# A change to a kernel

A Trainium2 kernel in raw Bass. Each change is traced through the code before it is run; then its result is given, and at the end why.

## The inputs

From the reference program:

~~~python
kernel_name = 'mk_gnn_preln_d2_gnn_r64_a2e471'
~~~

The reference program's inputs, by name, type and shape:

~~~text
x: float32 [100000, 128]
src: int32 [50000]
dst: int32 [50000]
edge_attr_20: float32 [50000, 20]
edge_weight: float32 [50000]
L0_gnn_W_l: float32 [128, 128]
L0_gnn_b_l: float32 [128]
L0_gnn_W_r: float32 [128, 128]
L0_gnn_b_r: float32 [128]
L0_gnn_att: float32 [4, 32]
L0_gnn_bias: float32 [128]
L1_gnn_W_in2f: float32 [128, 128]
L1_gnn_Wf1: float32 [20, 128]
L1_gnn_bf1: float32 [128]
L1_gnn_Wf2: float32 [128, 128]
L1_gnn_bf2: float32 [128]
L1_gnn_Wo1: float32 [128, 128]
L1_gnn_bo1: float32 [128]
L1_gnn_Wo2: float32 [128, 128]
L1_gnn_bo2: float32 [128]
~~~

## The kernel

This version passes the check below. Parts that the changes do not touch are left out, as marked.

~~~python
from contextlib import ExitStack
import concourse.bass as bass
from concourse import mybir
P = 128
F = 128
HEADS = 4
HC = F // HEADS
TILES = 4
C = TILES * P
J = 16
GROUP = J * P
QUADS = J // 4
J_ACT = J - 2
DST_ACT = 0
RX = 4
RN = 2
EPS = 1e-5
SLOPE = 0.2
SKIP = 1 << 20
EARLY = (1, 1)
ALU = mybir.AluOpType
ACT = mybir.ActivationFunctionType
F32 = mybir.dt.float32
BF16 = mybir.dt.bfloat16
I32 = mybir.dt.int32
def turn(k, u):
    return k + u // 2 + 1
def gnn(nc, x, src, dst, edge_attr, edge_weight, W_l, b_l, W_r, b_r, att, bias,
        W_in, Wf1, bf1, Wf2, bf2, Wo1, bo1, Wo2, bo2, out):
    N = x.shape[0]
    E = src.shape[0]
    RBF = edge_attr.shape[1]
    NC = -(-E // C)
    NC += NC % 2
    NG = -(-N // GROUP)
    FULL = E // C
    REST = E - FULL * C
    assert NG == NC // 2
    assert REST and NC == FULL + 1 and NC <= P and NC >= 6 and NG >= 4
    x1_dram = nc.dram_tensor("x1_dram", (N, F), F32).ap()
    x1_end_dram = nc.dram_tensor("x1_end_dram", (NC, P, TILES * F), F32).ap()
    sum_dram = nc.dram_tensor("sum_dram", (N + C, F), F32).ap()
    goes_dram = nc.dram_tensor("goes_dram", (NC, C), BF16).ap()
    src_dram = nc.dram_tensor("src_dram", (NC, C), F32).ap()
    keep_dram = nc.dram_tensor("keep_dram", (NC, C), BF16).ap()
    weight_dram = nc.dram_tensor("weight_dram", (NC, C), F32).ap()
    attr_dram = nc.dram_tensor("attr_dram", (NC * C, RBF), F32).ap()
    with ExitStack() as ctx:
        def sb(name, shape, dt=F32):
            return ctx.enter_context(nc.sbuf_tensor(name, shape, dt))
        def two(name, shape, dt=F32):
            return [sb(f"{name}{i}", shape, dt) for i in range(2)]
        def sem(name):
            return ctx.enter_context(nc.semaphore(name))
        def sems(name, n=2):
            return [sem(f"{name}{i}") for i in range(n)]
        bank = [ctx.enter_context(nc.psum_tensor(f"bank{i}", [P, 512], F32)) for i in range(8)]
# ... lines 58 to 75 left out
        ones3 = sb("ones3", [3, 512], BF16)
        index = sb("index", [P, 12 * NC], I32)
        columns = sb("columns", [P, 8 * NC])
        dump = sb("dump", [P, TILES])
# ... lines 80 to 83 left out
        def ring(name, n):
            return [sb(f"{name}{i}", [P, J * F]) for i in range(n)]
# ... lines 86 to 89 left out
        with ExitStack() as place:
            def at(name, shape, dt=F32):
                return place.enter_context(nc.sbuf_tensor(name, shape, dt))
# ... lines 93 to 101 left out
            def at2(name, shape, dt=F32):
                return [at(f"{name}{i}", shape, dt) for i in range(2)]
# ... lines 104 to 131 left out
        a_xd = two("a_xd", [P, TILES * F])
        a_ns = sb("a_ns", [P, TILES * F])
        a_nd = sb("a_nd", [P, TILES * F])
# ... lines 135 to 160 left out
        def stat(name, n, rings):
            return [{"six": sb(f"{name}_six{i}", [P, n, 6]),
                     "sum": sb(f"{name}_sum{i}", [P, n]),
                     "dif": sb(f"{name}_dif{i}", [P, n]),
                     "sq": sb(f"{name}_sq{i}", [P, n]),
                     "sq2": sb(f"{name}_sq2{i}", [P, n]),
                     "var": sb(f"{name}_var{i}", [P, n]),
                     "log": sb(f"{name}_log{i}", [P, n]),
                     "rstd": sb(f"{name}_rstd{i}", [P, n]),
                     "shift": sb(f"{name}_shift{i}", [P, n])}
                    for i in range(rings)]
        stat_d = stat("stat_d", J, 2)
        stat_e = stat("stat_e", 2 * TILES, 2)
        gidx = [sb(f"gidx{i}", [P, 8], I32) for i in range(2)]
        sidx = [sb(f"sidx{i}", [P, 4], I32) for i in range(2)]
# ... lines 176 to 221 left out
        N_CONST = 17
        N_RAW = 9
        in_slot = [len(range(i, NG, RN)) for i in range(RN)]
        HALF = NC // 2
        bound = N - 1
        ROUNDS = (NG - 1 - RX) // RX
        def early(s):
            return EARLY[s] * F
        def late(s):
            return 16 * (TILES - EARLY[1 - s])
        def node_rows(a, g):
            start = g * GROUP if not isinstance(g, int) or g < NG - 1 else N - GROUP
            return a[bass.ds(start, GROUP), :].rearrange("(p j) f -> p (j f)", p=P)
        block = ctx.enter_context(nc.Block())
        @block.sync
        def _(sp):
            def const(tile, a):
                sp.dma_start(tile, a).then_inc(load_const, 16)
# ... lines 240 to 252 left out
            def by_chunk(i, r0, r1, a):
                sp.dma_start(raw[r0:r1, i, :], a.rearrange("(r c) -> r c", c=C)).then_inc(load_raw, 16)
            def part(i, r, c0, a):
                sp.dma_start(raw[r:r + 1, i, c0:c0 + a.shape[0]], a.rearrange("(o c) -> o c", o=1)).then_inc(load_raw, 16)
# ... lines 257 to 281 left out
            def load(g, slot):
                sp.dma_start(d_x[slot][:, :], node_rows(x, g)).then_inc(xd_loaded[slot], 16)
            def store(g, slot):
                sp.wait_ge(d_x1_ready, QUADS * g + QUADS)
                sp.dma_start(node_rows(x1_dram, g), d_x1[slot % RN][:, :]).then_inc(x1_stored[slot % RN], 16)
            with sp.Fori(0, ROUNDS) as m:
                for i in range(RX):
                    store(m * RX + i, i)
                    load(m * RX + i + RX, i)
            for g in range(ROUNDS * RX, NG):
                if g == NG - 1:
                    sp.wait_ge(x1_stored[(g - 1) % RN], 16 * in_slot[(g - 1) % RN])
                store(g, g % RX)
                if g + RX < NG:
                    load(g + RX, g % RX)
            sp.wait_ge(store_setup, 96)
            sp.wait_ge(index_ready, 3)
            sum_flat = sum_dram.rearrange("n f -> (n f)")
            def clear(k):
                if isinstance(k, int) and k == NG - 1:
                    sp.dma_start(sum_flat[k * GROUP * F:(N + C) * F].rearrange("(p m) -> p m", p=P), zero[:, :]).then_inc(cleared, 16)
                else:
                    sp.dma_start(sum_flat[bass.ds(k * GROUP * F, GROUP * F)].rearrange("(p m) -> p m", p=P),
                                 zero[:, 0:J * F]).then_inc(cleared, 16)
            def load_gidx(k, u):
                s = u % 2
                sp.dma_start(gidx[s][:, :], index[:, bass.ds(12 * (2 * k + u), 8)]).then_inc(gidx_loaded[s], 16)
            def step_a(k, u, t0, gather=True, keep=True, end=True):
                s = u % 2
                if gather:
                    sp.wait_ge(src_gathered[s], 64 * turn(k, u))
                    sp.wait_ge(dst_gathered[s], 64 * turn(k, u))
                    load_gidx(k, u + 2)
                if keep:
                    if t0 >= 2:
                        sp.wait_ge(sum_scan, 2 * k + u - 1)
                    sp.dma_start(a_keep[s][:, :], keep_dram[bass.ds(2 * k + u, 1), :].broadcast_to([P, C])).then_inc(keep_loaded[s], 16)
                if end and t0 >= 3:
                    if t0 >= 5:
                        sp.wait_ge(early_scattered[1 - s], 16 * EARLY[1 - s] * turn(k, u - 5))
                        sp.sem_inc(sync_step, 1)
                    sp.dma_start(sidx[1 - s][:, :], index[:, bass.ds(12 * (2 * k + u - 3) + 8, 4)]).then_inc(sidx_ld[1 - s], 16)
                    sp.wait_ge(x1_ready, 2 * k + u - 2)
                    sp.dma_start(x1_end_dram[bass.ds(2 * k + u - 3, 1), :, :].rearrange("o p f -> (o p) f"),
                                 a_x1[1 - s][:, :]).then_inc(end_stored[1 - s], 16)
            load_gidx(0, 0)
            load_gidx(0, 1)
            for u in range(4):
                step_a(0, u, u)
                if u % 2:
                    clear(u // 2)
            with sp.Fori(2, HALF - 1) as k:
                for u in range(2):
                    step_a(k, u, 4 + u)
                clear(k)
            for u in range(5):
                step_a(HALF - 1, u, 4 + u, gather=False, keep=u < 2)
            clear(HALF - 1)
            for s in range(2):
                sp.wait_ge(end_stored[s], 16 * HALF)
                sp.wait_ge(early_scattered[s], 16 * EARLY[s] * HALF)
            sp.wait_ge(index_ready, 4)
            def load_rows_b(k, u, t0):
                s = u % 2
                t = 2 * k + u
                if t0 >= 2:
                    sp.wait_ge(b_xo_ready, t - 1)
                    sp.sem_inc(sync_step, 1)
                    sp.wait_ge(b_norm, t - 1)
                    sp.sem_inc(sync_step, 1)
                sp.dma_start(b_x[s][:, :], x1_end_dram[bass.ds(NC - 1 - t, 1), :, :].rearrange("o p f -> (o p) f")).then_inc(b_x_ld[s], 16)
                if t0 >= 2:
                    sp.wait_ge(x1_scattered[s], late(s) * turn(k, u - 2))
                    sp.sem_inc(sync_step, 1)
                sp.dma_start(sidx[s][:, :], index[:, bass.ds(12 * (NC - 1 - t) + 8, 4)]).then_inc(sidx_ld[s], 16)
                if t0 >= 2:
                    sp.wait_ge(b_fa_turned, t - 1)
                    sp.sem_inc(sync_step, 1)
                sp.dma_start(b_fa[s][:, :], attr_dram[bass.ds((NC - 1 - t) * C, C), :].rearrange("(p j) r -> p (j r)", p=P)).then_inc(b_fa_ld[s], 16)
            def step_b(k, u, t0, ahead=True):
                s = u % 2
# ... lines 363 to 365 left out
                if t0 >= 2:
                    sp.wait_ge(b_msg_ready, t - 1)
                    sp.sem_inc(sync_step, 1)
                sp.dma_start(b_goes[s][:, :], goes_dram[bass.ds(NC - 1 - t, 1), :].broadcast_to([P, C])).then_inc(b_goes_ld[s], 16)
                sp.dma_start(b_w[s][:, :], weight_dram[bass.ds(NC - 1 - t, 1), :].broadcast_to([P, C])).then_inc(b_w_ld[s], 16)
                if t0 >= 2:
                    sp.wait_ge(b_at_ready, t - 1)
                    sp.sem_inc(sync_step, 1)
                sp.dma_start(b_src[s][:, :], src_dram[bass.ds(NC - 1 - t, 1), :].broadcast_to([P, C])).then_inc(b_src_ld[s], 16)
                sp.dma_start(b_col[s][:, :], columns[:, bass.ds(8 * (NC - 1 - t), 8)]).then_inc(b_col_ld[s], 16)
            load_rows_b(0, 0, 0)
            for u in range(4):
                step_b(0, u, u)
            with sp.Fori(2, HALF - 1) as k:
                for u in range(2):
                    step_b(k, u, 4 + u)
# ... lines 382 to 385 left out
            def load_sums(g, slot):
                sp.dma_start(f_sums[slot][:, :], node_rows(sum_dram, g)).then_inc(f_sum_ld[slot], 16)
            def load_x1(g, slot):
                sp.dma_start(d_x[slot][:, :], node_rows(x1_dram, g)).then_inc(f_x1_ld[slot], 16)
            def step_f(g, slot, more=True):
                if more or g + RX < NG:
                    sp.wait_ge(f_turned, QUADS * g + QUADS)
                    load_sums(g + RX, slot)
                if more or g + RX - 1 < NG:
                    load_x1(g + RX - 1, (slot - 1) % RX)
                sp.wait_ge(f_out, QUADS * g + QUADS)
                sp.dma_start(node_rows(out, g), d_x1[slot % RN][:, :]).then_inc(out_stored[slot % RN], 16)
# ... lines 398 to 400 left out
            for g in range(RX):
                load_sums(g, g)
                if 0 < g < RX - 1:
                    load_x1(g, g)
            with sp.Fori(0, ROUNDS) as m:
                for i in range(RX):
                    step_f(m * RX + i, i)
# ... lines 408 to 414 left out
        def _(pool):
# ... lines 416 to 432 left out
            def gathers(k, u, t0):
                s = u % 2
                pool.wait_ge(gidx_loaded[s], 16 * turn(k, u))
                if t0 >= 2:
                    pool.wait_ge(norm_src, 2 * k + u - 1)
                pool.sem_inc(pool_step, 1)
                for j in range(TILES):
                    pool.indirect_dma_start(a_xs[s][:, j * F:(j + 1) * F], None, x,
                                            bass.IndirectOffsetOnAxis(ap=gidx[s][:, j:j + 1], axis=0)).then_inc(src_gathered[s], 16)
                if t0 >= 2:
                    pool.wait_ge(base_ready, 2 * k + u - 1)
                    pool.sem_inc(pool_step, 1)
                for j in range(TILES):
                    pool.indirect_dma_start(a_xd[s][:, j * F:(j + 1) * F], None, x,
                                            bass.IndirectOffsetOnAxis(ap=gidx[s][:, 4 + j:5 + j], axis=0)).then_inc(dst_gathered[s], 16)
            def early_scatters(k, u):
                s = u % 2
                pool.wait_ge(sidx_ld[s], 16 * turn(k, u))
                pool.wait_ge(early_ready, 2 * k + u + 1)
                pool.sem_inc(pool_step, 1)
                for j in range(EARLY[s]):
                    pool.indirect_dma_start(x1_dram, bass.IndirectOffsetOnAxis(ap=sidx[s][:, j:j + 1], axis=0),
                                            a_xo[s][:, j * F:(j + 1) * F], None,
                                            bounds_check=bound, oob_is_err=False).then_inc(early_scattered[s], 16)
            for i in range(RN):
                pool.wait_ge(x1_stored[i], 16 * in_slot[i])
# ... lines 459 to 467 left out
            def scatters(k, u):
                s = u % 2
                pool.wait_ge(sidx_ld[s], 16 * (turn(k, u) + HALF))
                pool.wait_ge(b_xo_ready, 2 * k + u + 1)
                pool.sem_inc(pool_step, 1)
                for j in range(EARLY[1 - s], TILES):
                    pool.indirect_dma_start(x1_dram, bass.IndirectOffsetOnAxis(ap=sidx[s][:, j:j + 1], axis=0),
                                            b_xo[s][:, j * F:(j + 1) * F], None,
                                            bounds_check=bound, oob_is_err=False).then_inc(x1_scattered[s], 16)
            def adds(k, u, first=False):
                s = u % 2
                pool.wait_ge(b_at_ready, 2 * k + u + 1)
                pool.wait_ge(b_sum_ready, 2 * k + u + 1)
                if not first:
                    pool.wait_ge(added[1 - s], 64 * turn(k, u - 1))
                pool.sem_inc(pool_step, 1)
                for j in range(TILES):
                    pool.indirect_dma_start(sum_dram, bass.IndirectOffsetOnAxis(ap=b_at[s][:, j:j + 1], axis=0),
                                            b_sum[s][:, j * F:(j + 1) * F], None, compute_op=ALU.add).then_inc(added[s], 16)
            for u in range(4):
                scatters(0, u)
# ... lines 489 to 494 left out
            for u in range(2):
                adds(HALF, u - 2)
        def statistics(dve, st, n, six_done, sumdif_done, sq_done, var_done, at, count):
            dve.wait_ge(six_done, count)
            dve.tensor_tensor(st["sum"][:, 0:n], st["six"][:, 0:n, 1], st["six"][:, 0:n, 4], ALU.add)
            dve.tensor_tensor(st["sq"][:, 0:n], st["six"][:, 0:n, 2], st["six"][:, 0:n, 5], ALU.add)
            dve.tensor_tensor(st["dif"][:, 0:n], st["six"][:, 0:n, 1], st["six"][:, 0:n, 4], ALU.subtract).then_inc(sumdif_done, 1)
            dve.wait_ge(sumdif_done, count)
            dve.scalar_tensor_tensor(out=st["sq2"][:, 0:n], in0=st["dif"][:, 0:n], scalar=F / 4.0, in1=st["dif"][:, 0:n],
                                     op0=ALU.mult, op1=ALU.mult).then_inc(sq_done, 1)
            dve.wait_ge(sq_done, count)
            dve.tensor_tensor(st["var"][:, 0:n], st["sq"][:, 0:n], st["sq2"][:, 0:n], ALU.add).then_inc(var_done, 1)
        def inverse_deviation(act, st, n, var_done, log_done, rstd_done, count):
            act.wait_ge(var_done, count)
            act.activation(st["log"][:, 0:n], st["var"][:, 0:n], ACT.Ln, scale=1.0 / F, bias=EPS).then_inc(log_done, 1)
            act.wait_ge(log_done, count)
            act.activation(st["rstd"][:, 0:n], st["log"][:, 0:n], ACT.Exp, scale=-0.5).then_inc(rstd_done, 1)
        def shifts(dve, st, n, rstd_done, shift_done, count):
            dve.wait_ge(rstd_done, count)
            dve.scalar_tensor_tensor(out=st["shift"][:, 0:n], in0=st["sum"][:, 0:n], scalar=-0.5, in1=st["rstd"][:, 0:n],
                                     op0=ALU.mult, op1=ALU.mult).then_inc(shift_done, 1)
        ONE = slice(0, 1)
        @block.vector
        def _(dve):
            n_setup = [0]
            def link(ins):
                n_setup[0] += 1
                ins.then_inc(setup, 1)
                dve.wait_ge(setup, n_setup[0])
# ... lines 524 to 529 left out
            dve.scalar_tensor_tensor(out=scatter_f[:, :], in0=goes_f[:, :], scalar=float(SKIP), in1=rawf[:, 1, :],
                                     op0=ALU.mult, op1=ALU.add).then_inc(keep_ready, 1)
            dve.tensor_copy(goes_b[:, :], goes_f[:, :]).then_inc(keep_ready, 1)
            dve.memset(ones[:, :], 1.0)
# ... lines 534 to 543 left out
            dve.tensor_scalar(att_lin[:, :], heads[:, :], cols[:, 0:1], SLOPE, ALU.mult, ALU.mult)
            dve.tensor_tensor(cols[:, 3:4], cols[:, 1:2], cols[:, 2:3], ALU.add).then_inc(weights_ready, 1)
            dve.tensor_scalar(bo1_all[:, :], ident[:, :], 0.0, cols[:, 5:6], ALU.mult, ALU.add)
            dve.tensor_scalar(cols[:, 6:7], cols[:, 5:6], -1.0, None, ALU.mult).then_inc(weights_ready, 1)
            dve.wait_ge(index_turned, 4)
            for j in range(TILES):
# ... lines 550 to 573 left out
            for j in range(TILES):
                last = dve.tensor_scalar(columns[:, :].rearrange("p (c i) -> p i c", i=8)[:, 4 + j, :],
                                         columns[:, :].rearrange("p (c i) -> p i c", i=8)[:, j, :],
                                         -1.0, dump[:, j:j + 1], ALU.mult, ALU.add)
            last.then_inc(index_ready, 1)
            def sums_d(g, slot, m, half):
                if half == 0:
                    dve.wait_ge(xd_loaded[slot], 16 * (m + 1))
                for j in range(half * J // 2, (half + 1) * J // 2):
                    last = dve.bn_stats(stat_d[slot % 2]["six"][:, j, :], d_x[slot][:, j * F:(j + 1) * F])
                if half:
                    last.then_inc(d_six, 1)
            def x1_d(g, slot, m, q):
                dve.wait_ge(d_mm, QUADS * g + q + 1)
                if q == 0 and not (isinstance(g, int) and g < RN):
                    dve.wait_ge(x1_stored[slot % RN], 16 * (RX // RN * m + slot // RN))
                dve.tensor_tensor(d_x1[slot % RN][:, q * 512:(q + 1) * 512], bank[2 + q % 2][:, :],
                                  d_x[slot][:, q * 512:(q + 1) * 512], ALU.add).then_inc(d_x1_ready, 1)
            def statistics_d(g, slot):
                if not (isinstance(g, int) and g < 2):
                    dve.wait_ge(d_norm_act, QUADS * (g - 1))
                    dve.wait_ge(d_norm_dve, g - 1)
                statistics(dve, stat_d[slot % 2], J, d_six, d_sumdif, d_sq, d_var, g, g + 1)
            def step_d(g, slot, m, front=True, back=True, back2=True, ahead=True):
# ... lines 598 to 600 left out
                if front:
                    st = stat_d[slot % 2]
                    shifts(dve, st, J, d_rstd, d_shift, g + 1)
                if back2:
                    x1_d(g - 2, *before2, 3)
                if front:
                    dve.wait_ge(d_shift, g + 1)
                    if not (isinstance(g, int) and g < RN):
                        dve.wait_ge(d_turned, QUADS * (g - 1))
                    for j in range(J_ACT, J):
                        last = dve.tensor_scalar(d_n[slot % RN][:, j * F:(j + 1) * F], d_x[slot][:, j * F:(j + 1) * F],
                                                 st["rstd"][:, j:j + 1], st["shift"][:, j:j + 1], ALU.mult, ALU.add)
                    last.then_inc(d_norm_dve, 1)
                if ahead:
# ... lines 615 to 622 left out
                    statistics_d(g + 1, after[0])
                if back:
                    x1_d(g - 1, *before, 2)
            sums_d(0, 0, 0, 0)
            sums_d(0, 0, 0, 1)
            statistics_d(0, 0)
            for g in range(RX):
                step_d(g, g, 0, back=g > 0, back2=g > 1)
            with dve.Fori(1, 1 + ROUNDS) as m:
                for i in range(RX):
                    step_d(m * RX + i, i, m)
            for g in range((1 + ROUNDS) * RX, NG + 1):
                step_d(g, g % RX, g // RX, front=g < NG, ahead=g < NG - 1)
            x1_d(NG - 1, (NG - 1) % RX, (NG - 1) // RX, 3)
            def sums_a(k, u):
                s = u % 2
                st = stat_e[s]
                dve.wait_ge(src_gathered[s], 64 * turn(k, u))
                for j in range(TILES):
                    dve.bn_stats(st["six"][:, j, :], a_xs[s][:, j * F:(j + 1) * F])
                dve.wait_ge(dst_gathered[s], 64 * turn(k, u))
                for j in range(TILES):
                    last = dve.bn_stats(st["six"][:, TILES + j, :], a_xd[s][:, j * F:(j + 1) * F])
                last.then_inc(six, 1)
            def norms_a(k, u, t0):
                s = u % 2
                t = 2 * k + u
                st = stat_e[s]
                if t0 >= 1:
                    dve.wait_ge(turned_dst, t)
                dve.wait_ge(shift, t + 1)
                for j in range(DST_ACT, TILES):
                    last = dve.tensor_scalar(a_nd[:, j * F:(j + 1) * F], a_xd[s][:, j * F:(j + 1) * F],
                                             st["rstd"][:, TILES + j:TILES + j + 1], st["shift"][:, TILES + j:TILES + j + 1],
                                             ALU.mult, ALU.add)
                last.then_inc(norm_dst, 1)
            def step_a(k, u, t0, ahead=True, front=True, mid=True, back=True):
                s = u % 2
                t = 2 * k + u
                o = 1 - s
                if mid:
                    dve.wait_ge(score_mm, t)
                    dve.wait_ge(keep_loaded[o], 16 * turn(k, u - 1))
                    if t0 == 1:
                        dve.memset(a_max[o][:, 0:1], 0.0).then_inc(max_carry, 1)
                        first = 0.0
                    else:
                        dve.tensor_copy(a_max[o][:, 0:1], a_max[s][:, C:C + 1]).then_inc(max_carry, 1)
                        first = a_max[s][:, C:C + 1]
                    dve.tensor_tensor_scan(a_max[o][:, 1:C + 1], a_keep[o][:, :], bank[5][:, :], first,
                                           ALU.mult, ALU.max).then_inc(max_scan, 1)
                    dve.wait_ge(max_carry, t)
                    dve.wait_ge(max_scan, t)
                    dve.tensor_tensor(a_d1[:, :], a_max[o][:, 0:C], a_max[o][:, 1:C + 1], ALU.subtract).then_inc(dif_decay, 1)
                    dve.tensor_tensor(a_d2[:, :], bank[5][:, :], a_max[o][:, 1:C + 1], ALU.subtract).then_inc(dif_score, 1)
                if back:
                    dve.wait_ge(out_turned, t - 1)
                    if t0 >= 4:
                        dve.wait_ge(end_stored[s], 16 * turn(k, u - 4))
                    dve.tensor_tensor(a_x1[s][:, :], bank[7][:, :], a_base[s][:, :], ALU.add).then_inc(x1_ready, 1)
                if ahead:
                    sums_a(k, u + 1)
                if back:
                    dve.wait_ge(x1_ready, t - 1)
                    if t0 >= 4:
                        dve.wait_ge(early_scattered[s], 16 * EARLY[s] * turn(k, u - 4))
                    dve.tensor_tensor(a_xo[s][:, 0:early(s)], a_x1[s][:, 0:early(s)], bo_row[:, 0:early(s)], ALU.add).then_inc(early_ready, 1)
                if front:
                    dve.wait_ge(base_mm, t + 1)
                    if back:
                        dve.wait_ge(x1_ready, t - 1)
                    dve.tensor_tensor(a_base[s][:, :], bank[6][:, :], a_xd[s][:, :], ALU.add).then_inc(base_ready, 1)
                if ahead:
                    statistics(dve, stat_e[o], 2 * TILES, six, sumdif, sq, var, t + 1, t + 2)
                if mid:
                    dve.wait_ge(exp_decay, t)
                    dve.scalar_tensor_tensor(out=a_dec[:, :], in0=a_decay[:, :], scalar=1.0, in1=a_keep[o][:, :],
                                             op0=ALU.min, op1=ALU.mult).then_inc(decay, 1)
                if ahead:
                    shifts(dve, stat_e[o], 2 * TILES, rstd, shift, t + 2)
                if mid:
                    dve.wait_ge(exp_score, t)
                    dve.wait_ge(decay, t)
                    dve.tensor_tensor_scan(a_den[o][:, :], a_dec[:, :], a_p[:, :], 0.0 if t0 == 1 else a_den[s][:, C - 1:C],
                                           ALU.mult, ALU.add).then_inc(den_scan, 1)
                    dve.tensor_tensor(a_pv[:, :], a_p[:, :], a_v[o][:, :], ALU.mult).then_inc(weighted, 1)
                    dve.wait_ge(den_scan, t)
                    dve.wait_ge(exp_self, t)
                    dve.tensor_tensor(a_all[:, :], a_den[o][:, :], a_ps[:, :], ALU.add).then_inc(den_all, 1)
                if mid:
                    dve.wait_ge(weighted, t)
                    dve.tensor_tensor_scan(a_sum[o][:, :], a_dec[:, :], a_pv[:, :], 0.0 if t0 == 1 else a_sum[s][:, C - 1:C],
                                           ALU.mult, ALU.add).then_inc(sum_scan, 1)
                if ahead:
                    norms_a(k, u + 1, t0 + 1)
                if mid:
                    dve.wait_ge(den_rec, t)
                    dve.wait_ge(sum_scan, t)
                    dve.tensor_tensor(a_o[o][:, :], a_sum[o][:, :], a_rec[:, :], ALU.mult).then_inc(att_out, 1)
            sums_a(0, 0)
            statistics(dve, stat_e[0], 2 * TILES, six, sumdif, sq, var, 0, 1)
            shifts(dve, stat_e[0], 2 * TILES, rstd, shift, 1)
            norms_a(0, 0, 0)
            for u in range(4):
                step_a(0, u, u, mid=u >= 1, back=u >= 2)
            with dve.Fori(2, HALF - 1) as k:
                for u in range(2):
                    step_a(k, u, 4 + u)
            step_a(HALF - 1, 0, 4)
            step_a(HALF - 1, 1, 5, ahead=False)
            step_a(HALF, 0, 4, ahead=False, front=False)
            step_a(HALF, 1, 5, ahead=False, front=False, mid=False)
            for s in range(2):
                dve.wait_ge(end_stored[s], 16 * HALF)
                dve.wait_ge(early_scattered[s], 16 * EARLY[s] * HALF)
            dve.memset(b_f[:, :], 1.0).then_inc(ones_set, 1)
            def sums_b(k, u, t0):
                s = u % 2
                dve.wait_ge(b_x_ld[s], 16 * turn(k, u))
                for j in range(TILES):
                    last = dve.bn_stats(stat_e[s]["six"][:, j, :], b_x[s][:, j * F:(j + 1) * F])
                last.then_inc(b_six, 1)
                statistics(dve, stat_e[s], TILES, b_six, b_sumdif, b_sq, b_var, 2 * k + u, 2 * k + u + 1)
                if t0 >= 2:
                    dve.wait_ge(x1_scattered[s], late(s) * turn(k, u - 2))
                dve.tensor_tensor(b_xo[s][:, early(1 - s):], b_x[s][:, early(1 - s):], bo_row[:, early(1 - s):], ALU.add).then_inc(b_xo_ready, 1)
            def step_b(k, u, t0, ahead=True, front=True, mid=True, back=True):
                s = u % 2
                o = 1 - s
                t = 2 * k + u
                if mid:
                    dve.wait_ge(b_hf, t)
                    dve.wait_ge(b_goes_ld[o], 16 * turn(k, u - 1))
                    dve.scalar_tensor_tensor(out=b_neg[:, :], in0=b_goes[o][:, :], scalar=1.0, in1=bank[3][:, :],
                                             op0=ALU.subtract, op1=ALU.mult).then_inc(b_neg_ready, 1)
                    dve.wait_ge(b_filter, t)
                    dve.wait_ge(b_w_ld[o], 16 * turn(k, u - 1))
                    dve.scalar_tensor_tensor(out=b_t[:, :], in0=bank[4][:, :], scalar=cols[:, 4:5], in1=b_w[o][:, :],
                                             op0=ALU.add, op1=ALU.mult).then_inc(b_t_ready, 1)
                    dve.wait_ge(b_neg_ready, t)
                    dve.tensor_tensor_scan(b_fill[o][:, ::-1], b_goes[o][:, ::-1], b_neg[:, ::-1],
                                           0.0 if t0 == 1 else b_fill[s][:, 0:1], ALU.mult, ALU.subtract).then_inc(b_fill_ready, 1)
                    dve.wait_ge(b_fill_ready, t)
                    dve.wait_ge(b_t_ready, t)
                    if t0 >= 2:
                        dve.wait_ge(b_msg_turned, t - 1)
                    dve.tensor_tensor(b_msg[:, :], b_fill[o][:, :], b_t[:, :], ALU.mult).then_inc(b_msg_ready, 1)
                if ahead:
                    sums_b(k, u + 1, t0 + 1)
                if front:
                    dve.wait_ge(b_ln_done, t + 1)
                    dve.scalar_tensor_tensor(out=b_s1[:, :], in0=bank[1][:, :], scalar=0.0, in1=b_ln[:, :],
                                             op0=ALU.max, op1=ALU.add).then_inc(b_s1_ready, 1)
                if mid:
                    dve.wait_ge(b_part1, t)
                    dve.tensor_tensor(b_rest[:, :], bank[5][:, :], b_rows[o][:, 0, :], ALU.subtract).then_inc(b_rest1, 1)
                if ahead:
                    shifts(dve, stat_e[o], TILES, b_rstd, b_shift, t + 2)
                if back:
                    dve.wait_ge(b_count, t - 1)
                    dve.scalar_tensor_tensor(out=b_dup[:, :], in0=bank[7][:, 0:TILES], scalar=1.0, in1=b_col[s][:, TILES:2 * TILES],
                                             op0=ALU.min, op1=ALU.mult).then_inc(b_dup_ready, 1)
                    dve.wait_ge(b_dup_ready, t - 1)
                    if t0 >= 4:
                        dve.wait_ge(added[s], 64 * turn(k, u - 4))
                    dve.tensor_tensor(b_at[s][:, :], b_dup[:, :], b_col[s][:, 0:TILES], ALU.add).then_inc(b_at_ready, 1)
                if mid:
                    dve.wait_ge(b_src_ld[o], 16 * turn(k, u - 1))
                    dve.wait_ge(b_col_ld[o], 16 * turn(k, u - 1))
                    if t0 >= 3:
                        dve.wait_ge(b_summed, t - 2)
# ... lines 794 to 803 left out
                    dve.tensor_tensor(b_before[:, :].rearrange("p (j c) -> p j c", j=TILES), own,
                                      lower[:, :].rearrange("p (j c) -> p j c", j=TILES), ALU.mult).then_inc(b_before_ready, 1)
            sums_b(0, 0, 0)
            shifts(dve, stat_e[0], TILES, b_rstd, b_shift, 1)
# ... lines 808 to 816 left out
            def f_ssp(c, q, c0):
                dve.wait_ge(f_ln, c + 1)
                if c0 >= 2:
                    dve.wait_ge(f_y, c - 1)
                dve.scalar_tensor_tensor(out=f_ssp_out[q % 2][:, :], in0=bank[q][:, :], scalar=cols[:, 6:7],
                                         in1=f_ln_out[q % 2][:, :], op0=ALU.max, op1=ALU.add).then_inc(f_s, 1)
            def f_rows(c, q, slot, m, c0):
                dve.wait_ge(f_y, c + 1)
                if q == 0:
                    dve.wait_ge(f_x1_ld[slot], 16 * (m + 1))
                    if c0 >= QUADS * RN:
                        dve.wait_ge(out_stored[slot % RN], 16 * (RX // RN * m + slot // RN))
                dve.tensor_tensor(d_x1[slot % RN][:, q * 512:(q + 1) * 512], bank[4 + q][:, :],
                                  d_x[slot][:, q * 512:(q + 1) * 512], ALU.add).then_inc(f_out, 1)
            def f_group(g, slot, m, g0):
                for q in range(QUADS):
                    f_ssp(QUADS * g + q, q, QUADS * g0 + q)
                    if q >= 2:
                        f_rows(QUADS * g + q - 2, q - 2, slot, m, QUADS * g0 + q - 2)
                    elif g0:
                        f_rows(QUADS * g + q - 2, QUADS + q - 2, (slot - 1) % RX, m if slot else m - 1, QUADS * g0 + q - 2)
            for g in range(RX):
                f_group(g, g, 0, g)
            with dve.Fori(1, 1 + ROUNDS) as m:
                for i in range(RX):
                    f_group(m * RX + i, i, m, RX)
# ... lines 843 to 847 left out
        def _(act):
            act.preload_act_table_set("natural_log_exp_and_others")
            def step_d(g, slot, front=True, back=True, ahead=True):
                if front:
                    act.wait_ge(d_shift, g + 1)
                    if not (isinstance(g, int) and g < RN):
                        act.wait_ge(d_turned, QUADS * (g - 1))
                for q in range(QUADS):
                    if back:
                        c = QUADS * (g - 1) + q
                        act.wait_ge(d_turned, c + 1)
                        if not (isinstance(c, int) and c < 2):
                            act.wait_ge(d_mm, c - 1)
                        act.activation(turned[q % 2][:, :], bank[q % 2][:, :], ACT.Relu).then_inc(d_relu, 1)
                    if front:
                        for j in range(4 * q, min(4 * q + 4, J_ACT)):
                            last = act.activation(d_n[slot % RN][:, j * F:(j + 1) * F], d_x[slot][:, j * F:(j + 1) * F], ACT.Relu,
                                                  scale=stat_d[slot % 2]["rstd"][:, j:j + 1], bias=stat_d[slot % 2]["shift"][:, j:j + 1])
                        last.then_inc(d_norm_act, 1)
                if ahead:
                    if not (isinstance(g, int) and g < 1):
                        act.wait_ge(d_norm_dve, g)
                    inverse_deviation(act, stat_d[(slot + 1) % 2], J, d_var, d_log, d_rstd, g + 2)
            inverse_deviation(act, stat_d[0], J, d_var, d_log, d_rstd, 1)
            for g in range(RX):
                step_d(g, g, back=g > 0)
            with act.Fori(1, 1 + ROUNDS) as m:
                for i in range(RX):
                    step_d(m * RX + i, i)
            for g in range((1 + ROUNDS) * RX, NG + 1):
                step_d(g, g % RX, front=g < NG, ahead=g < NG - 1)
            def norm_tile(to, rows, st, n, j):
                return act.activation(to[:, j * F:(j + 1) * F], rows[:, j * F:(j + 1) * F], ACT.Relu,
                                      scale=st["rstd"][:, n:n + 1], bias=st["shift"][:, n:n + 1])
            def norms_dst(k, u, t0):
                s = u % 2
                t = 2 * k + u
                act.wait_ge(shift, t + 1)
                if t0 >= 1:
                    act.wait_ge(turned_dst, t)
                for j in range(DST_ACT):
                    norm_tile(a_nd, a_xd[s], stat_e[s], TILES + j, j)
            def norms_src(k, u):
                s = u % 2
                for j in range(TILES):
                    last = norm_tile(a_ns, a_xs[s], stat_e[s], j, j)
                last.then_inc(norm_src, 1)
            def step_a(k, u, t0, ahead=True, front=True, mid=True):
                s = u % 2
                o = 1 - s
                t = 2 * k + u
                if front:
                    act.wait_ge(turned_src, t + 1)
                    if t0 >= 1:
                        act.wait_ge(edge_mm, t)
                    act.activation(a_hs[:, :], bank[0][:, :], ACT.Copy)
                    act.wait_ge(turned_dst, t + 1)
                    act.activation(a_hd[:, :], bank[1][:, :], ACT.Relu).then_inc(h_dst, 1)
                if mid:
                    act.wait_ge(dif_decay, t)
                    act.activation(a_decay[:, :], a_d1[:, :], ACT.Exp).then_inc(exp_decay, 1)
                    act.wait_ge(dif_score, t)
                    act.activation(a_p[:, :], a_d2[:, :], ACT.Exp).then_inc(exp_score, 1)
                    act.activation(a_ps[:, :], a_max[o][:, 1:C + 1], ACT.Exp, scale=-1.0).then_inc(exp_self, 1)
                if front:
                    act.wait_ge(self_mm, t + 1)
                    if t0 >= 1:
                        act.wait_ge(score_mm, t)
                    act.activation(a_us[:, :], bank[2][:, :], ACT.Relu, bias=cols[:, 3:4]).then_inc(self_relu, 1)
                if ahead:
                    inverse_deviation(act, stat_e[o], 2 * TILES, var, log_var, rstd, t + 2)
                if front:
                    act.wait_ge(v_mm, t + 1)
                    act.activation(a_v[s][:, :], bank[3][:, :], ACT.Copy).then_inc(v_copied, 1)
                if ahead:
                    norms_dst(k, u + 1, t0 + 1)
                if ahead:
                    norms_src(k, u + 1)
                if front:
                    act.wait_ge(edge_mm, t + 1)
                    act.activation(a_u[:, :], bank[4][:, :], ACT.Relu, bias=cols[:, 3:4]).then_inc(edge_relu, 1)
                if mid:
                    act.wait_ge(den_all, t)
                    act.activation(a_log[:, :], a_all[:, :], ACT.Ln).then_inc(den_log, 1)
                    act.wait_ge(den_log, t)
                    act.activation(a_rec[:, :], a_log[:, :], ACT.Exp, scale=-1.0).then_inc(den_rec, 1)
            act.wait_ge(weights_ready, 1)
            inverse_deviation(act, stat_e[0], 2 * TILES, var, log_var, rstd, 1)
            norms_dst(0, 0, 0)
            norms_src(0, 0)
            for u in range(4):
                step_a(0, u, u, mid=u >= 1)
            with act.Fori(2, HALF - 1) as k:
                for u in range(2):
                    step_a(k, u, 4 + u)
            step_a(HALF - 1, 0, 4)
            step_a(HALF - 1, 1, 5, ahead=False)
            step_a(HALF, 0, 4, ahead=False, front=False)
            def softplus(z, ab, ex, ln, z_done, abs_done, exp_done, ln_done, count, bias=0.0, between=lambda: None):
                act.wait_ge(z_done, count)
                act.activation(ab[:, :], z[:, :], ACT.Abs, bias=bias).then_inc(abs_done, 1)
                between()
                act.wait_ge(abs_done, count)
                act.activation(ex[:, :], ab[:, :], ACT.Exp, scale=-1.0).then_inc(exp_done, 1)
                act.wait_ge(exp_done, count)
                act.activation(ln[:, :], ex[:, :], ACT.Ln, scale=0.5, bias=0.5).then_inc(ln_done, 1)
            def norms_b(k, u, t0):
                s = u % 2
                t = 2 * k + u
                st = stat_e[s]
                act.wait_ge(b_shift, t + 1)
                if t0 >= 1:
                    act.wait_ge(b_turned, t)
                for j in range(TILES):
                    last = act.activation(b_n[:, j * F:(j + 1) * F], b_x[s][:, j * F:(j + 1) * F], ACT.Relu,
                                          scale=st["rstd"][:, j:j + 1], bias=st["shift"][:, j:j + 1])
                last.then_inc(b_norm, 1)
            def step_b(k, u, t0, ahead=True, front=True, mid=True, back=True):
# ... lines 966 to 984 left out
                if ahead:
                    inverse_deviation(act, stat_e[o], TILES, b_var, b_logv, b_rstd, t + 2)
                if mid:
                    act.wait_ge(b_rest1, t)
                    act.activation(b_rows[o][:, 1, :], b_rest[:, :], ACT.Copy).then_inc(b_part2, 1)
                if back:
                    act.wait_ge(b_summed, t - 1)
                    if t0 >= 4:
                        act.wait_ge(added[s], 64 * turn(k, u - 4))
                    act.activation(b_sum[s][:, :], bank[6][:, :], ACT.Copy).then_inc(b_sum_ready, 1)
                if ahead:
                    norms_b(k, u + 1, t0 + 1)
            act.wait_ge(ones_set, 1)
            inverse_deviation(act, stat_e[0], TILES, b_var, b_logv, b_rstd, 1)
            norms_b(0, 0, 0)
            for u in range(4):
                step_b(0, u, u, mid=u >= 1, back=u >= 2)
            with act.Fori(2, HALF - 1) as k:
                for u in range(2):
                    step_b(k, u, 4 + u)
# ... lines 1005 to 1008 left out
            def f_abs_of(c, q):
                act.wait_ge(f_turned, c + 1)
                act.activation(f_abs_out[q % 2][:, :], bank[q][:, :], ACT.Abs, bias=cols[:, 5:6]).then_inc(f_abs, 1)
            def f_network(c, q, c0, ahead=True):
                act.wait_ge(f_abs, c + 1)
                act.activation(f_exp_out[q % 2][:, :], f_abs_out[q % 2][:, :], ACT.Exp, scale=-1.0).then_inc(f_exp, 1)
                if ahead:
                    f_abs_of(c + 1, (q + 1) % QUADS)
                act.wait_ge(f_exp, c + 1)
                if c0 >= 2:
                    act.wait_ge(f_s, c - 1)
                act.activation(f_ln_out[q % 2][:, :], f_exp_out[q % 2][:, :], ACT.Ln, scale=0.5, bias=0.5).then_inc(f_ln, 1)
# ... lines 1021 to 1029 left out
        def _(pe):
            def turn_tiles(to, tiles, n=TILES, width=F):
                for j in range(n):
                    last = pe.transpose(to[0:width, j * P:(j + 1) * P], tiles[:, j * width:(j + 1) * width], ident[:, :])
                return last
# ... lines 1035 to 1045 left out
            def d_turn(g, slot, q):
                c = QUADS * g + q
                pe.wait_ge(d_norm_act, QUADS * g + q + 1)
                if q == QUADS - 1:
                    pe.wait_ge(d_norm_dve, g + 1)
                if not (isinstance(c, int) and c < 2):
                    pe.wait_ge(d_relu, c - 1)
                turn_tiles(bank[q % 2], d_n[slot % RN][:, q * 512:(q + 1) * 512]).then_inc(d_turned, 1)
            def d_multiply(g, q):
                c = QUADS * g + q
                to = bank[2 + q % 2]
                if not (isinstance(c, int) and c < 2):
                    pe.wait_ge(d_x1_ready, c - 1)
                pe.matmul(to[:, :], ones3[:, 0:P], bias_d3[:, :, :].rearrange("k j f -> k (j f)"), start=True, stop=False)
                pe.wait_ge(d_relu, c + 1)
                for j in range(4):
                    last = pe.matmul(to[:, j * F:(j + 1) * F], turned[q % 2][:, j * P:(j + 1) * P], wl[:, :],
                                     start=False, stop=(j == 3))
                last.then_inc(d_mm, 1)
            def step_d(g, slot):
                d_turn(g, slot, 0)
                for q in range(1, QUADS):
                    d_turn(g, slot, q)
                    d_multiply(g, q - 1)
                d_multiply(g, QUADS - 1)
# ... lines 1071 to 1078 left out
            def turn_a(t):
                pe.wait_ge(norm_src, t + 1)
                turn_tiles(bank[0], a_ns).then_inc(turned_src, 1)
            def step_a(k, u, t0, ahead=True, front=True, back=True):
                s = u % 2
                t = 2 * k + u
                if front:
                    pe.wait_ge(norm_dst, t + 1)
                    turn_tiles(bank[1], a_nd).then_inc(turned_dst, 1)
                if back:
                    pe.wait_ge(att_out, t - 1)
                    if t0 >= 3:
                        pe.wait_ge(x1_ready, t - 2)
                    turn_tiles(bank[7], a_o[s]).then_inc(out_turned, 1)
                if front:
                    if t0 >= 1:
                        pe.wait_ge(base_ready, t)
                    pe.matmul(bank[6][:, :], ones3[:, 0:P], bias3[:, :, :].rearrange("k j f -> k (j f)"), start=True, stop=False)
                    pe.wait_ge(h_dst, t + 1)
                    for j in range(TILES):
                        last = pe.matmul(bank[6][:, j * F:(j + 1) * F], a_hd[:, j * P:(j + 1) * P], wl[:, :],
                                         start=False, stop=(j == TILES - 1))
                    last.then_inc(base_mm, 1)
                    if t0 >= 1:
                        pe.wait_ge(edge_relu, t)
                    pe.matmul(bank[2][:, :], wlr[:, :], a_hd[:, :], start=True, stop=True).then_inc(self_mm, 1)
                    pe.matmul(bank[3][:, :], neg_wl[:, :], a_hd[:, :], start=True, stop=False)
                    pe.matmul(bank[3][:, :], wl[:, :], a_hs[:, :], start=False, stop=True).then_inc(v_mm, 1)
                    pe.matmul(bank[4][:, :], wl[:, :], a_hs[:, :], start=True, stop=False)
                    pe.matmul(bank[4][:, :], wr[:, :], a_hd[:, :], start=False, stop=True).then_inc(edge_mm, 1)
                    if t0 >= 1:
                        pe.wait_ge(dif_score, t)
                    pe.wait_ge(self_relu, t + 1)
                    pe.matmul(bank[5][:, :], neg_att_relu[:, :], a_us[:, :], start=True, stop=False)
                    pe.wait_ge(v_copied, t + 1)
                    pe.matmul(bank[5][:, :], att_lin[:, :], a_v[s][:, :], start=False, stop=False)
                if ahead:
                    turn_a(t + 1)
                if front:
                    pe.wait_ge(edge_relu, t + 1)
                    pe.matmul(bank[5][:, :], att_relu[:, :], a_u[:, :], start=False, stop=True).then_inc(score_mm, 1)
# ... lines 1120 to 1129 left out
            def step_b(k, u, t0, front=True, mid=True, back=True):
                s = u % 2
                t = 2 * k + u
                if front:
                    pe.wait_ge(b_fa_ld[s], 16 * turn(k, u))
                    if t0 >= 1:
                        pe.wait_ge(b_f_ready, t)
# ... lines 1137 to 1188 left out
            def f_turn(c, q, slot, m, c0):
                if q == 0:
                    pe.wait_ge(f_sum_ld[slot], 16 * (m + 1))
                if c0 >= 4:
                    pe.wait_ge(f_s, c - 3)
                turn_tiles(bank[q], f_sums[slot][:, q * 512:(q + 1) * 512]).then_inc(f_turned, 1)
            def f_second(c, q, c0):
                if c0 >= 4:
                    pe.wait_ge(f_out, c - 3)
                pe.wait_ge(f_s, c + 1)
                for j in range(TILES):
                    last = pe.matmul(bank[4 + q][:, j * F:(j + 1) * F], f_ssp_out[q % 2][:, j * P:(j + 1) * P], wo2[:, :],
                                     start=True, stop=True)
                last.then_inc(f_y, 1)
            def f_group(g, slot, m, g0):
                for q in range(QUADS):
                    c, c0 = QUADS * g + q, QUADS * g0 + q
                    f_turn(c, q, slot, m, c0)
                    if c0 >= 2:
                        f_second(c - 2, (q - 2) % QUADS, c0 - 2)
# ... lines 1209 to 1218 left out
_INS = ['x', 'src', 'dst', 'edge_attr_20', 'edge_weight', 'L0_gnn_W_l', 'L0_gnn_b_l', 'L0_gnn_W_r', 'L0_gnn_b_r',
        'L0_gnn_att', 'L0_gnn_bias', 'L1_gnn_W_in2f', 'L1_gnn_Wf1', 'L1_gnn_bf1', 'L1_gnn_Wf2', 'L1_gnn_bf2',
        'L1_gnn_Wo1', 'L1_gnn_bo1', 'L1_gnn_Wo2', 'L1_gnn_bo2']
def kernel(**inputs):
# ... lines 1223 to 1228 left out
    for name in _INS:
        a = _np.ascontiguousarray(inputs[name])
        arrays[f"in_{name}"] = a
        args.append(nc.dram_tensor(f"in_{name}", a.shape, _mybir.dt.from_np(a.dtype), kind="ExternalInput").ap())
    out = nc.dram_tensor("out", inputs['x'].shape, _mybir.dt.float32, kind="ExternalOutput").ap()
# ... lines 1234 to 1237 left out
~~~

## The check

Each version is built for the chip and then run in the instruction-level simulator with its race detector on. The run must end, and the outputs must be finite and agree with the reference within bounds. A version can fail by a data race, a semaphore race, a deadlock, NaN or inf, wrong values, a read of memory that it has not written, or a refusal by the build. The simulator fills memory that was never written with NaN and refuses most reads of bytes that still belong to an earlier tile.

## Change 1, to the kernel above

~~~diff
--- before.py
+++ after.py
@@ -11,7 +11,6 @@
 GROUP = J * P
 QUADS = J // 4
 J_ACT = J - 2
-DST_ACT = 0
 RX = 4
 RN = 2
 EPS = 1e-5
@@ -308,6 +307,11 @@
                 sp.dma_start(gidx[s][:, :], index[:, bass.ds(12 * (2 * k + u), 8)]).then_inc(gidx_loaded[s], 16)
             def step_a(k, u, t0, gather=True, keep=True, end=True):
                 s = u % 2
+                if end and t0 >= 3:
+                    if t0 >= 5:
+                        sp.wait_ge(early_scattered[1 - s], 16 * EARLY[1 - s] * turn(k, u - 5))
+                        sp.sem_inc(sync_step, 1)
+                    sp.dma_start(sidx[1 - s][:, :], index[:, bass.ds(12 * (2 * k + u - 3) + 8, 4)]).then_inc(sidx_ld[1 - s], 16)
                 if gather:
                     sp.wait_ge(src_gathered[s], 64 * turn(k, u))
                     sp.wait_ge(dst_gathered[s], 64 * turn(k, u))
@@ -317,25 +321,21 @@
                         sp.wait_ge(sum_scan, 2 * k + u - 1)
                     sp.dma_start(a_keep[s][:, :], keep_dram[bass.ds(2 * k + u, 1), :].broadcast_to([P, C])).then_inc(keep_loaded[s], 16)
                 if end and t0 >= 3:
-                    if t0 >= 5:
-                        sp.wait_ge(early_scattered[1 - s], 16 * EARLY[1 - s] * turn(k, u - 5))
-                        sp.sem_inc(sync_step, 1)
-                    sp.dma_start(sidx[1 - s][:, :], index[:, bass.ds(12 * (2 * k + u - 3) + 8, 4)]).then_inc(sidx_ld[1 - s], 16)
                     sp.wait_ge(x1_ready, 2 * k + u - 2)
                     sp.dma_start(x1_end_dram[bass.ds(2 * k + u - 3, 1), :, :].rearrange("o p f -> (o p) f"),
                                  a_x1[1 - s][:, :]).then_inc(end_stored[1 - s], 16)
             load_gidx(0, 0)
             load_gidx(0, 1)
-            for u in range(4):
+            for u in range(6):
                 step_a(0, u, u)
                 if u % 2:
                     clear(u // 2)
-            with sp.Fori(2, HALF - 1) as k:
+            with sp.Fori(3, HALF - 1) as k:
                 for u in range(2):
-                    step_a(k, u, 4 + u)
+                    step_a(k, u, 6 + u)
                 clear(k)
             for u in range(5):
-                step_a(HALF - 1, u, 4 + u, gather=False, keep=u < 2)
+                step_a(HALF - 1, u, 6 + u, gather=False, keep=u < 2)
             clear(HALF - 1)
             for s in range(2):
                 sp.wait_ge(end_stored[s], 16 * HALF)
@@ -644,18 +644,6 @@
                 for j in range(TILES):
                     last = dve.bn_stats(st["six"][:, TILES + j, :], a_xd[s][:, j * F:(j + 1) * F])
                 last.then_inc(six, 1)
-            def norms_a(k, u, t0):
-                s = u % 2
-                t = 2 * k + u
-                st = stat_e[s]
-                if t0 >= 1:
-                    dve.wait_ge(turned_dst, t)
-                dve.wait_ge(shift, t + 1)
-                for j in range(DST_ACT, TILES):
-                    last = dve.tensor_scalar(a_nd[:, j * F:(j + 1) * F], a_xd[s][:, j * F:(j + 1) * F],
-                                             st["rstd"][:, TILES + j:TILES + j + 1], st["shift"][:, TILES + j:TILES + j + 1],
-                                             ALU.mult, ALU.add)
-                last.then_inc(norm_dst, 1)
             def step_a(k, u, t0, ahead=True, front=True, mid=True, back=True):
                 s = u % 2
                 t = 2 * k + u
@@ -713,8 +701,6 @@
                     dve.wait_ge(weighted, t)
                     dve.tensor_tensor_scan(a_sum[o][:, :], a_dec[:, :], a_pv[:, :], 0.0 if t0 == 1 else a_sum[s][:, C - 1:C],
                                            ALU.mult, ALU.add).then_inc(sum_scan, 1)
-                if ahead:
-                    norms_a(k, u + 1, t0 + 1)
                 if mid:
                     dve.wait_ge(den_rec, t)
                     dve.wait_ge(sum_scan, t)
@@ -722,7 +708,6 @@
             sums_a(0, 0)
             statistics(dve, stat_e[0], 2 * TILES, six, sumdif, sq, var, 0, 1)
             shifts(dve, stat_e[0], 2 * TILES, rstd, shift, 1)
-            norms_a(0, 0, 0)
             for u in range(4):
                 step_a(0, u, u, mid=u >= 1, back=u >= 2)
             with dve.Fori(2, HALF - 1) as k:
@@ -885,10 +870,12 @@
                 act.wait_ge(shift, t + 1)
                 if t0 >= 1:
                     act.wait_ge(turned_dst, t)
-                for j in range(DST_ACT):
-                    norm_tile(a_nd, a_xd[s], stat_e[s], TILES + j, j)
+                for j in range(TILES):
+                    last = norm_tile(a_nd, a_xd[s], stat_e[s], TILES + j, j)
+                last.then_inc(norm_dst, 1)
             def norms_src(k, u):
                 s = u % 2
+                act.wait_ge(shift, 2 * k + u + 1)
                 for j in range(TILES):
                     last = norm_tile(a_ns, a_xs[s], stat_e[s], j, j)
                 last.then_inc(norm_src, 1)
@@ -920,8 +907,6 @@
                     act.wait_ge(v_mm, t + 1)
                     act.activation(a_v[s][:, :], bank[3][:, :], ACT.Copy).then_inc(v_copied, 1)
                 if ahead:
-                    norms_dst(k, u + 1, t0 + 1)
-                if ahead:
                     norms_src(k, u + 1)
                 if front:
                     act.wait_ge(edge_mm, t + 1)
@@ -931,10 +916,12 @@
                     act.activation(a_log[:, :], a_all[:, :], ACT.Ln).then_inc(den_log, 1)
                     act.wait_ge(den_log, t)
                     act.activation(a_rec[:, :], a_log[:, :], ACT.Exp, scale=-1.0).then_inc(den_rec, 1)
+                if ahead:
+                    norms_dst(k, u + 1, t0 + 1)
             act.wait_ge(weights_ready, 1)
             inverse_deviation(act, stat_e[0], 2 * TILES, var, log_var, rstd, 1)
+            norms_src(0, 0)
             norms_dst(0, 0, 0)
-            norms_src(0, 0)
             for u in range(4):
                 step_a(0, u, u, mid=u >= 1)
             with act.Fori(2, HALF - 1) as k:
~~~

### Trace

1. Diff in order.
   - `DST_ACT` goes.
   - SP `step_a`: the `sidx[1-s]` load and its `early_scattered` wait move ahead of the gather and keep parts.
   - SP loops: six peeled steps, `Fori(3, HALF - 1)`, t0 = 6 + u afterwards.
   - DVE: `norms_a`, with its `turned_dst` and `shift` waits and its `norm_dst` increment, goes, as do both calls.
   - ACT: `norms_dst` writes all four tiles of `a_nd` and increments `norm_dst`; `norms_src` gains a `shift` wait; `norms_dst` moves to the end of the step, after `den_rec`; in the prologue src precedes dst.

2. SP coverage, with t = 2k+u. The peeled steps are t = 0..5 with `clear(0..2)`, the loop takes k = 3..HALF-2, and the tail takes t = NC-2..NC+2. `NG == NC // 2` and `NG >= 4` give HALF >= 4, so k = 2 is never repeated. At HALF = 4 the loop's range would be empty; here HALF = 49. `clear(2)` is not `NG - 1`. The gidx loads reach chunk NC-1 at k = HALF-2, u = 1. The sidx loads cover chunks 0..NC-1: t = 3 loads 0 and t = NC+2 loads NC-1. Totals match `16 * HALF` on `end_stored` and the `+ HALF` in `scatters`.

3. Can an early sidx load overwrite offsets still in use? Before the change, an even loop step had t0 = 4 and no scatter wait; it leaned on `sum_scan >= t-1`, which DVE gives after waiting for scatter t-5. That lean is gone, so the new wait must be right.
   - t = 3 and t = 4 load sidx[0] and sidx[1] for the first time.
   - t = 5 waits `early_scattered[0] >= 16*turn(0,0)` = 16, chunk 0.
   - t = 6 (k=3, u=0, t0=6) waits `early_scattered[1] >= 16*turn(3,-5)` = 16*(3-3+1) = 16, chunk 1, and then loads chunk 3.
   - t = 7 waits slot 0 at 16*turn(3,-4) = 32, chunk 2.
   - The tail t = NC+2 (u = 4) waits for chunk NC-3 in slot 1, value 16*(HALF-1).
   
   The peel to six exists so that every step from 5 on waits. Overwriting is closed.

4. Could different increments meet these counts? Scatter t-3 needs `sidx_ld` for t-3, loaded only after scatter t-5 is complete, so one scatter per slot semaphore is in flight. The sidx load of t-3 is complete before scatter t-3, and the next load on that semaphore waits for that scatter. The Trainium skill's DMA page warns about two DMAs in flight sharing a semaphore; that situation does not arise here. The other t0 tests (2 and 3) give the same branches for 4+u and 6+u.

5. Does SP block itself? At step t it now wants scatter t-5 before loading gidx t+2. Scatter t-5 needs sidx from SP step t-2 and `early_ready` t-4 from DVE step t-3. That DVE step needs gathers only through chunk t-2, whose gidx came at SP step t-4. The Pool main loop is left out, so its exact interleaving is unseen; the printed dependencies all point backwards.

6. First write of `a_nd` is now by ACT. The left-out lines hold the overlaid setup tensors. ACT waits `shift >= 1`, which DVE gives from `shifts`, its last instruction before the removed `norms_a(0,0,0)`, so ACT inherits the ordering the DVE write had. Tiles 0..3 are written, and the increment is on the last; ScalarE is strict FIFO with completion-attached updates per the Trainium skill's PSUM page.

7. Values. ACT applies Relu before the transpose where DVE did not, but `a_hd` is read through `ACT.Relu` from bank[1]. Relu twice equals Relu once. Scale is rstd and bias is shift, the same affine. `TILES + j` picks the dst columns.

8. Fresh statistics on ACT: rstd is written by ACT and read by ACT. `norms_src(t+1)` now waits `shift >= t+2`; DVE issues that shift after `rstd >= t+2`, so both operands have landed. Formerly `norms_dst`, placed ahead, supplied this wait; the new line replaces it, in the prologue too. The later `norms_dst` repeats it.

9. Overwrites around ACT's later `a_xd` read. Pool's dst gather t+1 refills the slot of chunk t-1 after `base_ready >= t`. That count follows `base_mm`, `h_dst`, `turned_dst` and `norm_dst` for chunk t-1, so the ACT read is finished. `a_nd` for t+1 waits `turned_dst >= t+1`, chunk t turned. Bank 1: PE waited `h_dst >= t+1` in step t before transposing chunk t+1. The src gather still waits `norm_src`.

10. Is `stat_e[o]` overwritten under the later dst read? At step t DVE writes `shift` of chunk t+1 over chunk t-1 after `base_mm >= t+1`, which implies norm_dst of chunks t-1 and t. `six`, `sum` and the rest are read by DVE or by ACT's Ln and Exp, not by the norms. ACT's new rstd follows its own old norms, already seen through `turned_dst`. In phase B, `stat_e` is reused after the last base work, so it is ordered as well.

11. Waits lost on DVE: `turned_dst` protected only `a_nd`, and `shift` only the scalar reads of `norms_a`. Step t's remaining neighbours keep `weighted`, `sum_scan` and `den_rec`. a_o is protected by `out_turned` in the prior step, a_max by `exp_self`.

12. Cycle from moving `norms_dst` past `den_rec`? PE step t+1 needs `norm_dst >= t+2`. ACT reaches it after `den_all >= t`, from DVE step t. That needs `base_mm >= t+1` and `out_turned >= t-1` (PE step t), and `exp_decay`, `exp_score`, `exp_self` and `rstd` from earlier in ACT step t. The `edge_relu` wait on ACT needs `edge_mm >= t+1`, also PE step t, placed before PE waits for `norm_src >= t+2`. In the first step mid is off and `norms_dst(0,1)` needs only turned_dst 1 and shift 2. On the last, ahead=False leaves no extra. No cycle.

13. Weighing: no fault is met. The riskiest new access is the early `sidx[1-s]` load, closed by the `early_scattered` wait that now holds for every t >= 5 through t0 = 6 + u. The next is ACT's late read of `a_xd`, closed by `base_ready` before the dst gather. The unseen Pool loop leaves a little doubt; the forecast is a pass.

Verdict before the run: it passes the check (chance of passing: 90 in 100).

### Result

The version passed the check. It also gave the right result on a Trainium2 chip.

## Why change 1 passed

A near version failed with a data race:

~~~text
RaceCondition: Single-core race (core 0)
WRITE(sidx1) without proper synchronization with prior op READ(sidx1) that updates early_scattered1 to 16, but this WRITE only waited on early_scattered1 >= 0. The current op is SDMA packets on HWDGE queue of SP (qSPDynamicHW) engines 0,1,2,3,4,5,6,7,8,9,10,11,12,13,14,15 (#155 on engine 0).
Prior Instruction I-939 :  PL DMACopy out=[dt.float32@x1_dram_set:[[128, 100000], [1, 128]]] in=[dt.float32@a_xo1_set:[[512, 128], [1, 128]], dt.int32@sidx1_set:[[4, 128], [1, 1]], R[Pool_val_99999_937]] queue=qPoolDynamic mode=Copy oob_is_err=False cce_op=AluOpType.bypass single_packet=False ant_dge_precooked=False  update:S[early_scattered1]+=16
[cut]
~~~

From that version to this one:

~~~diff
--- before.py
+++ after.py
@@ -327,14 +327,14 @@
             load_gidx(0, 0)
             load_gidx(0, 1)
-            for u in range(4):
+            for u in range(6):
                 step_a(0, u, u)
                 if u % 2:
                     clear(u // 2)
-            with sp.Fori(2, HALF - 1) as k:
+            with sp.Fori(3, HALF - 1) as k:
                 for u in range(2):
-                    step_a(k, u, 4 + u)
+                    step_a(k, u, 6 + u)
                 clear(k)
             for u in range(5):
-                step_a(HALF - 1, u, 4 + u, gather=False, keep=u < 2)
+                step_a(HALF - 1, u, 6 + u, gather=False, keep=u < 2)
             clear(HALF - 1)
             for s in range(2):
~~~

The easiest place to break is the `sidx` load, which this change moves above the keep part of SP's `step_a`. In the first kernel an even loop step had t0 = 4, so `if t0 >= 5` emitted no wait there. The load was protected by `sp.wait_ge(sum_scan, 2 * k + u - 1)`, because DVE reaches that count only after its own wait for scatter t-5. Once moved, the load runs ahead of that wait.

In this version six steps are peeled and the loop passes `6 + u`, so every step from t = 5 on waits on `early_scattered[1 - s]`. At t = 6 the wait is 16*turn(3, -5) = 16, which means chunk 1 has been scattered before chunk 3's offsets enter `sidx1`.

The near version kept `range(4)`, `Fori(2, HALF - 1)` and `4 + u`. Its step k = 3, u = 0 had t0 = 4 and skipped the wait. The message fits exactly: a write of `sidx1` against the scatter that raises `early_scattered1` to 16, with only `>= 0` waited. The step index itself is likely, as the message does not print it.

The deciding rule comes from the code and the message: a load over scatter offsets must wait for that scatter's completion. The moved `norm_dst` work on ACT also holds, since `base_ready` follows it before the dst gather refills `a_xd`.

The trace in hindsight. The forecast was right. Step 3 decided it: it saw that the old even step leaned on `sum_scan`, that the move removed this, and that t0 = 6 + u puts the wait back. Recounted, its values hold: 16 at t = 5, 16 at t = 6, 32 at t = 7, and 16*(HALF-1) at t = NC+2. Step 5 rested partly on the left-out Pool loop and said so; the passing run settles that doubt about a hang in the simulator, and the chip run gave the right result too. Step 6 touched left-out setup lines but closed on the printed `shift` wait.

To carry over. When a load moves ahead of another wait in a software-pipelined loop, check whether that wait was indirectly protecting its buffer, and evaluate the guard's trip constant (here `t0 >= 5`) for each unrolled position of the loop body, even and odd.
